# A change to a kernel

A Trainium2 kernel in Tile. Each change is traced through the code before it is run; then its result is given, and at the end why.

## The inputs

From the reference program:

~~~python
kernel_name = 'mk_decoder_postln_d4_seqx_r8_2b7f1e'
~~~

The reference program's inputs, by name, type and shape:

~~~text
x: float32 [8, 56, 256]
ctx_512: float32 [8, 1500, 64]
L0_attn_Wq: float32 [256, 2048]
L0_attn_Wk: float32 [256, 1024]
L0_attn_Wv: float32 [256, 1024]
L0_attn_Wg: float32 [256, 8]
L0_attn_Wc: float32 [2048, 256]
L0_attn_bc: float32 [256]
L0_xattn_Wq: float32 [2048, 256]
L0_xattn_w_kc_q: float32 [16, 128, 192]
L0_xattn_w_kc_kv: float32 [16, 128, 64]
L0_xattn_W_qr: float32 [16, 192, 64]
L0_xattn_W_kr: float32 [16, 64, 64]
L0_xattn_Wo: float32 [256, 2048]
L0_ffn_w_router: float32 [256, 128]
L0_ffn_w_gate: float32 [256, 1024]
L0_ffn_w_up: float32 [256, 1024]
L0_ffn_w_down: float32 [128, 256]
L0_ffn_amplitudes: float32 [128, 8, 2]
L0_ffn_expert_scale: float32 [128]
L0_ffn_shared_w_gate: float32 [256, 256]
L0_ffn_shared_w_up: float32 [256, 256]
L0_ffn_shared_w_down: float32 [256, 256]
L1_attn_q_weight: float32 [256, 256]
L1_attn_k_weight: float32 [256, 256]
L1_attn_v_weight: float32 [256, 256]
L1_attn_o_weight: float32 [256, 256]
L1_attn_q_bias: float32 [256]
L1_attn_k_bias: float32 [256]
L1_attn_v_bias: float32 [256]
L1_attn_o_bias: float32 [256]
L1_xattn_Wq: float32 [256, 256]
L1_xattn_Wkv_expand: float32 [512, 64]
L1_xattn_Wout: float32 [256, 256]
L1_ffn_router_w: float32 [16, 256]
L1_ffn_router_bias: float32 [16]
L1_ffn_Wu: float32 [16, 256, 128]
L1_ffn_Wg: float32 [16, 256, 128]
L1_ffn_Wd: float32 [16, 128, 256]
L1_ffn_Su: float32 [1, 256, 256]
L1_ffn_Sg: float32 [1, 256, 256]
L1_ffn_Sd: float32 [1, 256, 256]
L2_attn_q_w: float32 [256, 256]
L2_attn_kv_w: float32 [128, 256]
L2_attn_c_w: float32 [256, 256]
L2_xattn_Wq: float32 [2048, 256]
L2_xattn_w_kc_q: float32 [16, 128, 192]
L2_xattn_w_kc_kv: float32 [16, 128, 64]
L2_xattn_W_qr: float32 [16, 192, 64]
L2_xattn_W_kr: float32 [16, 64, 64]
L2_xattn_Wo: float32 [256, 2048]
L2_ffn_gate_w: float32 [8, 256]
L2_ffn_w_gate: float32 [8, 128, 256]
L2_ffn_w_up: float32 [8, 128, 256]
L2_ffn_w_down: float32 [8, 256, 128]
L2_ffn_sh_gate: float32 [256, 256]
L2_ffn_sh_up: float32 [256, 256]
L2_ffn_sh_down: float32 [256, 256]
L2_ffn_se_gate_w: float32 [1, 256]
L3_attn_norm_w: float32 [256]
L3_attn_wq: float32 [2048, 256]
L3_attn_wk: float32 [2048, 256]
L3_attn_wv: float32 [2048, 256]
L3_attn_wo: float32 [256, 2048]
L3_attn_qA: float32 [16, 256]
L3_attn_qB: float32 [2048, 16]
L3_attn_kA: float32 [16, 256]
L3_attn_kB: float32 [2048, 16]
L3_attn_vA: float32 [16, 256]
L3_attn_vB: float32 [2048, 16]
L3_attn_oA: float32 [16, 2048]
L3_attn_oB: float32 [256, 16]
L3_xattn_Wq: float32 [2048, 256]
L3_xattn_w_kc_q: float32 [16, 128, 192]
L3_xattn_w_kc_kv: float32 [16, 128, 64]
L3_xattn_W_qr: float32 [16, 192, 64]
L3_xattn_W_kr: float32 [16, 64, 64]
L3_xattn_Wo: float32 [256, 2048]
L3_ffn_router_w: float32 [8, 256]
L3_ffn_wg: float32 [8, 256, 176]
L3_ffn_wu: float32 [8, 256, 176]
L3_ffn_wd: float32 [8, 176, 256]
L3_ffn_sg: float32 [256, 352]
L3_ffn_su: float32 [256, 352]
L3_ffn_sd: float32 [352, 256]
~~~

## The kernel

This version passes the check below. Parts that the changes do not touch are left out, as marked.

~~~python
from contextlib import ExitStack, contextmanager, nullcontext
import numpy as np
import concourse.bass as bass
import concourse.tile as tile
from concourse import bass_isa, mybir
from concourse._compat import with_exitstack
F32 = mybir.dt.float32
BF16 = mybir.dt.bfloat16
U32 = mybir.dt.uint32
AF = mybir.ActivationFunctionType
ALU = mybir.AluOpType
AX = mybir.AxisListType
PSUM = bass.MemoryType.PSUM
NB, S, D = 8, 56, 256
T = NB * S
TT = 112
NT = T // TT
L, DC = 1500, 64
HL = L // 2
KB, NKB = 32, 47
KP = 24
# ... lines 22 to 35 left out
def _consts():
# ... lines 37 to 56 left out
    def tables(n, dim):
        inv = (f(1.0) / f(10000.0) ** (np.arange(0, dim, 2, dtype=f) / f(dim))).astype(f)
        ang = (np.arange(n, dtype=f)[:, None] * inv[None, :]).astype(f)
        return np.sin(ang).astype(f), np.cos(ang).astype(f)
# ... lines 61 to 66 left out
    parts["r2_sin"] = sin[:, pair].T * np.where(p % 2 == 0, -1.0, 1.0).astype(f)[:, None]
    half = 64
    theta = (f(1.0) / f(10000.0) ** (np.arange(half, dtype=f) / f(half))).astype(f)
    ang = (np.arange(S, dtype=f)[:, None] * theta[None, :]).astype(f)
    ang = np.concatenate([ang, ang], axis=-1)
    parts["r3_cos"] = np.cos(ang).astype(f).T
    parts["r3_sin"] = np.sin(ang).astype(f).T * np.where(p < half, -1.0, 1.0).astype(f)[:, None]
    cols, at = [], 0
# ... lines 75 to 80 left out
    sin, cos = (np.repeat(a, 2, axis=-1) for a in tables(L, DC))
    sin = sin * np.where(np.arange(DC) < DC // 2, -1.0, 1.0).astype(f)
    cos, sin = (np.tile(_blocks(a[None]), (4, 1)).reshape(128, 3, 1, -1) for a in (cos, sin))
    rope = np.concatenate([cos, sin], axis=2).reshape(128, -1)
    return np.concatenate(cols, axis=1).astype(f), rope.astype(f)
CONSTS, KV_ROPE = _consts()
def _spread(dk):
    i = np.arange(128) % 32
    head = i if dk == 8 else np.where(i < 16, i % 8 // 4 * 8 + i // 8 * 4 + i % 4, -1)
    return (head[:, None] == np.arange(D)[None, :] // dk).astype(np.float32)
# ... lines 91 to 93 left out
def _beside(*arrays):
    out = []
    for a in arrays:
        a = np.asarray(a)
        a = a.reshape(a.shape[0], -1)
        if a.shape[0] < 128:
            a = np.concatenate([a, np.zeros((128 - a.shape[0], a.shape[1]), a.dtype)])
        out.append(a)
    return np.ascontiguousarray(np.concatenate(out, axis=1))
# ... lines 103 to 105 left out
def _pack(i):
# ... lines 107 to 115 left out
    w["l0a_t"] = _beside(_rows(i[p + "Wg"]), np.broadcast_to(i[p + "bc"], (128, D)))
# ... lines 117 to 129 left out
        w[f"l{n}x_v"] = i[p + "w_kc_kv"].transpose(1, 0, 2).reshape(128, -1)
    p = "L0_ffn_"
    w["l0f_g"] = _groups(i[p + "w_gate"], 512)
    w["l0f_u"] = _groups(i[p + "w_up"], 512)
    w["l0f_1"] = _beside(_rows(i[p + "w_router"]), i[p + "w_down"], _rows(i[p + "shared_w_gate"]))
    w["l0f_2"] = _beside(_rows(i[p + "shared_w_up"]), _rows(i[p + "shared_w_down"]))
    w["l0f_t"] = _beside(i[p + "amplitudes"], i[p + "expert_scale"][:, None])
    p = "L1_attn_"
    names = [p + n + "_weight" for n in "qkvo"]
# ... lines 139 to 145 stand in the diff
    w["l1x_2"] = _beside(kv[:D].T, kv[D:].T, ctx[:, :S].transpose(2, 0, 1).reshape(DC, T))
    w["l1x_t"] = _spread(16)
    p = "L1_ffn_"
    for n, k in (("g", "Wu"), ("u", "Wg")):
        w[f"l1f_{n}"] = _groups(i[p + k].transpose(1, 0, 2).reshape(D, -1), 512)
    w["l1f_d"] = i[p + "Wd"].transpose(1, 0, 2).reshape(128, -1)
    w["l1f_1"] = _beside(_rows(i[p + "Su"][0]), _rows(i[p + "Sg"][0]))
    w["l1f_2"] = _beside(
# ... lines 154 to 160 left out
    w["l2a_1"] = _beside(*[_rows(a.T) for a in (q, swapped(q), k, swapped(k))])
    w["l2a_2"] = _beside(_rows(kv[64:].T), _rows(i[p + "c_w"].T), _spread(16))
# ... lines 163 to 166 left out
    w["l2f_1"] = _beside(_rows(i[p + "sh_gate"].T), _rows(i[p + "sh_up"].T))
    w["l2f_2"] = _beside(
# ... lines 169 to 173 left out
    w["l3a_o"] = _rows(i[p + "wo"].T)
    def lows(parts):
        low = np.zeros((4, 32, 3 * D), np.float32)
        for at, (narrow, wide, n) in zip(low, parts):
# ... lines 178 to 185 left out
    for n, k in (("g", "wg"), ("u", "wu")):
        own = i[p + k].transpose(1, 0, 2).reshape(D, -1)
        w[f"l3f_{n}"] = _groups(np.concatenate([own, i[p + "s" + n], np.zeros((D, 288), own.dtype)], axis=1), 512)
    down = np.concatenate([i[p + "wd"].reshape(-1, D), i[p + "sd"], np.zeros((32, D), np.float32)])
    w["l3f_d"] = _rows(down)
    w["l3f_e"] = (np.arange(96)[:, None] % 32 == np.arange(11 * 128)[None, :] // 176).astype(np.float32)
# ... lines 192 to 201 left out
class Decoder:
    def __init__(self, ctx, tc, ins, out):
        self.tc, self.nc, self.ins, self.out = tc, tc.nc, ins, out
        pool = lambda name, bufs, **k: ctx.enter_context(tc.tile_pool(name=name, bufs=bufs, **k))
# ... lines 206 to 210 left out
        nc.scalar.dma_start(self.C, ins["consts"])
        self.X = self.cpool.tile([TT, NT, D], F32, name="X")
        nc.sync.dma_start(self.X, ins["x"])
        self.xT = self.cpool.tile([128, 2, T], F32, name="xT")
        dram = pool("dram", 1, space=bass.MemoryType.DRAM)
        self.kv = dram.tile([NB * KB, KP * 2 * DC], F32, name="kv")
        self.kvT = dram.tile([NB, 128, KP * KB], F32, name="kvT")
        self.loaded = {}
        self.ident = self.const("ident")
        self.ones = self.const("ones")
        self.idb = self.cpool.tile([128, 128], BF16, name="idb")
        nc.vector.tensor_copy(self.idb, self.ident)
# ... lines 223 to 228 left out
    def const(self, name):
        at, rows, cols = CONST_COLS[name]
        return self.C[:rows, at : at + cols]
# ... lines 232 to 239 left out
    def bank2(self, name):
        return self.ps2.tile([128, 2, 512], F32, tag="ps2", name=name)
    def bank(self, name):
        if self.ps1 is None:
            return self.bank2(name)[:, 0, :]
        return self.ps1.tile([128, 512], F32, tag="ps1", name=name)
# ... lines 246 to 262 left out
    def fields(self, name, *cols):
        (t,), at, out = self.parts(name), 0, []
        for c in cols:
            out.append(t[:, at : at + c])
            at += c
        assert at == t.shape[1], (name, at, t.shape)
        return out
    def heads(self, name, n=128):
        parts = [t.rearrange("p (c m) -> p c m", c=2) for t in self.parts(name)]
        per = parts[0].shape[2] // n
# ... lines 273 to 275 left out
    def rowsets(self, name, n):
        parts = self.parts(name)
        per = parts[0].shape[1] // n
        return lambda j: parts[j // per][:, j % per * n : (j % per + 1) * n]
    def mm(self, out, terms, fixed=False):
        for n, (lhsT, rhs) in enumerate(terms):
            ins = self.nc.tensor.matmul(out, lhsT, rhs, start=n == 0, stop=n == len(terms) - 1)
            if fixed:
                self.tc.keep_in_program_order(ins)
    def ordered(self, call, *args, **kw):
        now = self.nc.cur_bb.bb.instructions
        old = len(now)
        call(*args, **kw)
        now = self.nc.cur_bb.bb.instructions
        assert len(now) > old
        for i in range(old, len(now)):
            before = next((x for x in reversed(now[:i]) if x.engine == now[i].engine), None)
            if before is not None:
                self.tc.add_manual_dep(
                    now[i], before.name, mybir.DependencyInfo(mybir.DependencyClass.NoSync, mybir.DependencyReason.DATA),
                    reason="order",
                )
# ... lines 298 to 304 left out
    def tok(self, t):
        return slice(t * TT, (t + 1) * TT)
    def transpose_x(self, src, dst, scale=None):
# ... lines 308 to 326 left out
    def finish(self, terms_of, twice=False, last=False, early=True, turn=True):
        mv = self.moments()
        for t in range(NT):
            self.add(mv, t, terms_of(t), twice)
            if early and t == NT - 2:
                self.norm(mv, range(NT - 1), last)
        groups = (range(NT - 1), range(NT - 1, NT)) if early else (range(NT),)
        self.norm(mv, groups[-1], last)
        if turn and not last:
            for tiles in groups:
                self.turn_x(tiles)
    def moments(self):
        return self.small.tile([TT, NT, 2], F32, tag="mv", name="mv")
    def add(self, mv, t, terms, twice=False):
        nc, X = self.nc, self.X
        ps = self.bank("ps_y")
# ... lines 343 to 350 left out
    def norm(self, mv, tiles, last=False):
        nc, X, of = self.nc, self.X, slice(tiles[0], tiles[-1] + 1)
# ... lines 353 to 357 left out
    def turn_x(self, tiles, ps=None):
        nc, of = self.nc, slice(tiles[0] * TT, (tiles[-1] + 1) * TT)
# ... lines 360 to 365 left out
    def expanded(self, pool, n):
        sel = pool.tile([n, n, 128], F32, name="sel")
        self.nc.vector.tensor_copy(sel, self.ident[:n, :n].unsqueeze(2).to_broadcast([n, n, 128]))
        return sel
    def expanded3(self, pool, n):
        sel = pool.tile([96, n, 128], BF16, bufs=1, name="sel3")
        self.nc.gpsimd.tensor_copy(sel, self.const("thirds")[:96, :n].unsqueeze(2).to_broadcast([96, n, 128]))
        return sel
    def context(self, pool):
# ... lines 375 to 386 left out
        def rotate(step):
            raw, turn = shaped(loaded[step]), shaped(pool.tile([128, n], F32, bufs=1, name="turn"))
# ... lines 389 to 395 left out
        def store(step):
            third, half = divmod(step, 2)
            own = loaded.pop(step)
            nc.gpsimd.dma_start(self.kv[half * 128 : (half + 1) * 128, third * n : (third + 1) * n], own)
            ps = self.bank2("ps_kvT")
            for j in range(KP // 3):
                ins = nc.tensor.transpose(ps[:, j // 4, j % 4 * 128 : (j % 4 + 1) * 128], own[:, j * 128 : (j + 1) * 128], self.ident)
# ... lines 403 to 415 left out
    def l0_attn(self):
        nc, tc, ident = self.nc, self.tc, self.ident
        wq, wk, wv = (self.heads(f"l0a_{n}") for n in "qkv")
# ... lines 419 to 421 left out
        xT = self.xT
        with tc.tile_pool(name="l0a", bufs=2) as pool, tc.tile_pool(name="ctx", bufs=2) as cpool:
            rotate, store = self.context(cpool)
            yT = pool.tile([128, 16, T], F32, bufs=1, name="yT")
            sel = self.expanded(pool, 8)
# ... lines 427 to 438 left out
            R = 64 + S
            def own(u):
                return slice(0, 64) if u == 0 else slice(64, R)
# ... lines 442 to 448 left out
            made, scored = {}, {}
            nc.gpsimd.tensor_tensor(self.X, self.X, bc[:TT].unsqueeze(1).to_broadcast([TT, NT, D]), ALU.add)
            def products(h):
# ... lines 452 to 456 left out
                kps = self.bank("ps_k")
# ... lines 458 to 481 left out
            def gather(h):
# ... lines 483 to 487 left out
                rec = pool.tile([128, 2, T], F32, name="rec")
# ... lines 489 to 547 left out
    def xattn(self, n):
        nc, tc = self.nc, self.tc
        qrT, krT = self.rowsets(f"l{n}x_r", 192), self.rowsets(f"l{n}x_k", DC)
        kckv, wo = self.rowsets(f"l{n}x_v", DC), self.rowsets(f"l{n}x_o", D)
        with tc.tile_pool(name="xa", bufs=1) as outer:
# ... lines 553 to 565 left out
        for half in range(2):
# ... lines 567 to 591 left out
        for odd, call in enumerate((self.nc.scalar.copy, self.nc.vector.tensor_copy)):
# ... lines 593 to 599 left out
        for odd in range(2):
# ... lines 601 to 608 left out
        xT = self.xT
        kcq = [a.rearrange("p (j k) -> p j k", j=8) for a in self.parts(f"l{n}x_c")]
        wq = [a.rearrange("p (j k m) -> p j k m", j=2, k=2) for a in self.parts(f"l{n}x_q")]
# ... lines 612 to 642 left out
        xT, nc = self.xT, self.nc
        wq, kcq = self.heads(f"l{n}x_q"), self.rowsets(f"l{n}x_c", 192)
# ... lines 645 to 648 left out
        def projected(h):
            ps = self.bank("ps_qh")
            self.mm(ps[:, :T], [(wq(c, h), xT[:, c, :]) for c in range(2)], fixed=True)
            qh = heads[h] = pool.tile([128, T], F32, name="qh")
            nc.scalar.copy(qh, ps[:, :T])
# ... lines 654 to 660 left out
            turn = pool.tile([96, 2, T], F32, name="turn")
# ... lines 662 to 691 left out
    def x_tiles(self, pool, P, qa, wm, kckv, wo, kvs, kvTs, rows_of, columns):
        nc = self.nc
        QL = HL // 2
        NI, NJ, CELL, do = 7, 6, 8 * KB, self.ordered
        mv = self.moments()
        sums, es, diags = {}, {}, {}
        sc4, acc = P[:, 0:4], P[:, 4:8]
# ... lines 699 to 702 left out
        num, other, rec = (pool.tile([128, 512], F32, name=name) for name in ("num", "other", "rec"))
# ... lines 704 to 719 left out
                    sums[b] = pool.tile([128, 8], F32, bufs=3, name="sums")
# ... lines 721 to 739 left out
        def gather(b, j, to=acc):
# ... lines 741 to 762 left out
        def kept(quarter):
            to = wm[:, 2 * quarter : 2 * quarter + 2, :].rearrange("p j (c n) -> p (j c) n", c=2)
# ... lines 765 to 773 left out
        def spread(b):
# ... lines 775 to 786 left out
        def spread_out(rec=rec):
            do(nc.scalar.copy, by_query(rec), by_quarter(acc[:, :, 256:384]))
        def half_of(to, odd, swap, of=acc, quarters=slice(0, 4)):
            mine, its = (slice(DC * o, DC * (o + 1)) for o in (odd, odd ^ swap))
# ... lines 791 to 794 left out
        def place(b, engine, odd, num=num, rec=rec):
# ... lines 796 to 886 left out
        for quarters in (slice(0, 2), slice(2, 4)):
            for odd in range(2):
                half_of(twin, odd, 1, sc4, quarters)
            for odd in range(2):
                mine = slice(DC * odd, DC * (odd + 1))
                a, c = (by_query(x[mine])[:, quarters] for x in (last, twin))
                do(nc.vector.tensor_tensor, a, c, by_quarter(sc4[mine, quarters, 96 * odd : 96 * odd + 128]), ALU.add)
        for odd in range(2):
            place(b, nc.vector, odd, last, inv)
        self.turn_x(range(t), acc[:, 0:2])
        x, ps = self.X[:, t, :], sc4[:TT, 0, 256:512]
# ... lines 898 to 903 left out
    def router(self, pool, w, n, k, eps=0.0, bias=None, best_of_scores=False):
        nc, xT, ident = self.nc, self.xT, self.ident
        small = lambda name, *shape: pool.tile([TT, *shape], F32, bufs=1, name=name)
        ps = self.bank("ps_lg")
# ... lines 908 to 951 left out
        ps = self.bank("ps_comb")
# ... lines 953 to 959 left out
        ps = self.bank2("ps_glu")
# ... lines 961 to 971 left out
    def l0_ffn(self):
# ... lines 973 to 976 left out
        amp, scale = self.fields("l0f_t", 16, 1)
        wr, sg, su, sd = (a.rearrange("p (c n) -> p c n", c=2) for a in (wr, sg, su, sd))
        with tc.tile_pool(name="l0f", bufs=2) as pool:
# ... lines 980 to 1004 left out
    def l1_ffn(self):
# ... lines 1006 to 1009 left out
        sd, wr, bias = self.fields("l1f_2", 512, 32, 16)
        wr, sg, su, sd = (a.rearrange("p (c n) -> p c n", c=2) for a in (wr, sg, su, sd))
        with tc.tile_pool(name="l1f", bufs=2) as pool:
            comb = self.router(pool, wr, 16, 2, bias=bias)
            sel = self.expanded3(pool, 16)
# ... lines 1015 to 1018 left out
            for e in range(16):
                self.glu(pool, h[:, e, :], lambda c: gate(c, e), lambda c: up(c, e), (sel[:, e, :], comb))
            self.finish(
                lambda t: [(h[:, 16 + j, self.tok(t)], sd[:, j, :]) for j in range(2)]
                + [(h[:, e, self.tok(t)], wd(e)) for e in range(16)]
            )
    def l2_ffn(self):
# ... lines 1026 to 1028 left out
        sg, su = self.fields("l2f_1", 512, 512)
        sd, wr, se = self.fields("l2f_2", 512, 16, 256)
        sg, su, sd, wr, se = (a.rearrange("p (c n) -> p c n", c=2) for a in (sg, su, sd, wr, se))
        with tc.tile_pool(name="l2f", bufs=2) as pool:
            comb = self.router(pool, wr, 8, 2)
            sel = self.expanded3(pool, 8)
            ps = self.bank("ps_se")
            self.mm(ps[:, :T], [(se[:, c, :], self.xT[:, c, :]) for c in range(2)])
# ... lines 1037 to 1039 left out
            for j in range(2):
                at = slice(j * 128, (j + 1) * 128)
                self.glu(pool, h[:, 8 + j, :], lambda c: sg[:, c, at], lambda c: su[:, c, at])
                nc.gpsimd.tensor_tensor(h[:, 8 + j, :], h[:, 8 + j, :], sig, ALU.mult)
            for e in range(8):
                self.glu(pool, h[:, e, :], lambda c: gate(c, e), lambda c: up(c, e), (sel[:, e, :], comb))
            self.finish(
                lambda t: [(h[:, 8 + j, self.tok(t)], sd[:, j, :]) for j in range(2)]
                + [(h[:, e, self.tok(t)], wd(e)) for e in range(8)],
                turn=False,
            )
    def l3_ffn(self):
# ... lines 1052 to 1054 left out
        (wr,) = self.fields("l3f_t", 16)
        wr = wr.rearrange("p (c n) -> p c n", c=2)
        with tc.tile_pool(name="l3f", bufs=2) as pool:
# ... lines 1058 to 1061 left out
            sel = lambda j: wide[:, j * 128 : (j + 1) * 128]
# ... lines 1063 to 1065 left out
            for j in (11, 12, 13, *range(11)):
                cut = lambda f: lambda c: f(c, j)[:, : rows(j)]
                self.glu(pool, h[: rows(j), j, :], cut(gate), cut(up), (sel(j), comb) if j < 11 else None)
            self.finish(
                lambda t: [(h[: rows(j), j, self.tok(t)], wd(j)[: rows(j)]) for j in (11, 12, 13, *range(11))], last=True
            )
    def softmax8(self, pool, ps, scale, sums):
# ... lines 1073 to 1078 left out
        nc.vector.tensor_tensor(e4, view, mx.unsqueeze(3).to_broadcast([TT, 2, 4, TT]), ALU.subtract)
        nc.scalar.activation(e, e, AF.Exp, scale=scale)
        nc.vector.tensor_reduce(sums, e, AX.X, ALU.add)
        return e
    def transposed8(self, pool, e):
        nc = self.nc
        ps = self.bank2("ps_pT")
        for j in range(8):
            nc.tensor.transpose(ps[:TT, j // 4, (j % 4) * TT : (j % 4 + 1) * TT], e[:, j, :], self.ident[:TT, :TT])
        eT = pool.tile([TT, 8, TT], F32, name="probT")
        nc.scalar.copy(eT.rearrange("p (u j) k -> p u (j k)", u=2), ps[:TT, :, :T])
        return eT
    def head_values(self, pool, terms, dk, groups=16):
        nc = self.nc
# ... lines 1093 to 1140 stand in the diff
        for e in E:
            nc.gpsimd.memset(e[:, :, S:], 0.0)
        sums = pool.tile([128, NT, 32], F32, bufs=1, name="sums")
# ... lines 1144 to 1150 stand in the diff
        def pe(*args, **kw):
            tc.keep_in_program_order(nc.tensor.matmul(*args, **kw))
        def scores(n):
            t, unit = units[n]
            ps = self.bank2("ps_s")
            if causal:
                for r in range(2):
                    pe(ps[:, r, :T], idb, later, start=True, stop=False)
            for c, at in ((unit, slice(0, T)),) if dk == 8 else ((0, slice(0, T // 2)), (1, slice(T // 2, T))):
                for r in range(2):
                    rows = slice(64 * r, 64 * r + 64)
                    for u in range(2):
                        pe(
                            ps[64 * u : 64 * u + 64, r, at], q[rows, c, 2 * t + u, :],
                            KX[rows, c, 2 * t + u].rearrange("p j s -> p (j s)"), start=not causal, stop=not causal or at.stop == T,
# ... lines 1166 to 1171 left out
            nc.vector.tensor_tensor(e4, view, mx.unsqueeze(3).to_broadcast([128, 2, 8, S]), ALU.subtract)
            nc.scalar.activation(e[:, :, :S], e[:, :, :S], AF.Exp, scale=scale)
            nc.vector.tensor_reduce(sums[:, t, 16 * unit : 16 * unit + 16], e[:, :, :S], AX.X, ALU.add)
        ets = {}
        def turned(n):
            e = E[n % 3].rearrange("p (j i) k -> p j (i k)", i=2)
            eT = ets[n] = pool.tile([128, 8, 2, S], F32, name="eT")
            for r in range(2):
                ps = self.bank("ps_eT")
                for j in range(4):
                    tc.keep_in_program_order(nc.tensor.transpose(ps[:, j * 128 : (j + 1) * 128], e[:, 4 * r + j, :], ident))
                of = ps.rearrange("p (j q) -> p j q", q=64)[:, :, :S]
                nc.scalar.copy(eT[:, 4 * r : 4 * r + 4].rearrange("p j u q -> p (j u) q"), of)
        def outputs(n):
            t, unit = units[n]
            eT = ets.pop(n)
            for u in range(2):
                b = 2 * t + u
                for j in range(8):
                    r = j // 4
                    if dk == 8:
                        c, group, of, first, last = unit, 2 * r + j % 4 // 2, 8 * unit + j, j % 2 == 0, j % 2 == 1
                    else:
                        c, group, first, last = j % 4 // 2, 2 * r + j % 2, True, True
                        of = 4 * c + group
                    pe(
# ... lines 1198 to 1223 stand in the diff
        r = pool.tile(list(s.shape), F32, bufs=1, name="r" + name)
        nc.vector.reciprocal(r, s)
        nc.vector.tensor_tensor(out, x, r.unsqueeze(2).to_broadcast(list(x.shape)), ALU.mult)
        nc.vector.tensor_scalar(out, out, ROUND, ROUND, ALU.add, ALU.subtract)
        nc.vector.tensor_scalar(out, out, 7.0, -8.0, ALU.min, ALU.max)
        nc.vector.tensor_tensor(out, out, s.unsqueeze(2).to_broadcast(list(x.shape)), ALU.mult)
    def decompose(self, pool, src, res):
        nc, ident = self.nc, self.ident
        G = T // 32
        tile_ = lambda name, *n: pool.tile([128, *n], F32, bufs=1, name=name)
        x = src.rearrange("p c (g k) -> p (c g) k", k=32)
        y = res.rearrange("p c (g k) -> p (c g) k", k=32)
        lo, mid, cmax = tile_("lo", 2 * G), tile_("mid", 2 * G), tile_("cmax", 2 * G)
        top_ = tile_("hi", 2 * G)
        nc.vector.tensor_reduce(top_, x, AX.X, ALU.max)
        nc.vector.tensor_reduce(lo, x, AX.X, ALU.min)
        nc.vector.tensor_tensor(mid, top_, lo, ALU.add)
        nc.vector.tensor_scalar_mul(mid, mid, 0.5)
        nc.vector.tensor_tensor(cmax, top_, mid, ALU.subtract)
        nc.vector.tensor_tensor(lo, mid, lo, ALU.subtract)
        nc.vector.tensor_tensor(cmax, cmax, lo, ALU.max)
        t1, top = tile_("t1", G), pool.tile([G, 1], F32, bufs=1, name="top")
        nc.vector.tensor_tensor(t1, cmax[:, :G], cmax[:, G:], ALU.max)
        ps = self.bank("ps_top")
        nc.tensor.transpose(ps[:G, :128], t1, ident)
        nc.vector.tensor_tensor(y, x, mid.unsqueeze(2).to_broadcast([128, 2 * G, 32]), ALU.subtract)
        nc.vector.tensor_reduce(top, ps[:G, :128], AX.X, ALU.max)
        ps = self.bank("ps_tmax")
        nc.tensor.transpose(ps[:, :G], top.to_broadcast([G, 128]), ident[:G, :G])
        tmax = tile_("tmax", 2, G)
        nc.vector.tensor_copy(tmax, ps[:, :G].unsqueeze(1).to_broadcast([128, 2, G]))
        tmax = tmax.rearrange("p c g -> p (c g)")
        f, over = tile_("f", 2 * G), tile_("over", 2 * G, 7)
        steps = self.const("doubling").unsqueeze(1).to_broadcast([128, 2 * G, 7])
        nc.vector.tensor_tensor(over, tmax.unsqueeze(2).to_broadcast([128, 2 * G, 7]), steps, ALU.mult)
        nc.vector.tensor_tensor(over, over, cmax.unsqueeze(2).to_broadcast([128, 2 * G, 7]), ALU.is_lt)
        nc.vector.tensor_tensor(over, over, steps, ALU.mult)
        nc.vector.tensor_reduce(f, over, AX.X, ALU.add)
        nc.vector.tensor_scalar_add(f, f, 2.0**-7)
        nc.vector.tensor_tensor(f, f, tmax, ALU.mult)
        nc.vector.tensor_scalar(f, f, 1.0 / 7.0, 1e-9, ALU.mult, ALU.max)
        self.qdq(pool, y, y, f, "x")
        return mid
    def l1_attn(self):
        nc, tc, ident = self.nc, self.tc, self.ident
        G = T // 32
        nat = [a.rearrange("p (a n) -> p a n", a=4) for a in self.parts("l1a_n")]
        wT_ = [a.rearrange("p (m c n) -> p m c n", m=2, c=2) for a in self.parts("l1a_w")]
# ... lines 1272 to 1277 stand in the diff
                s = wp.tile([128, 8], F32, name="ws")
                dq = wp.tile([128, 8, D], F32, name="dq")
                for k in range(2):
                    nc.vector.tensor_reduce(s[:, 4 * k : 4 * k + 4], nat[k], AX.X, ALU.max, apply_absolute_value=True)
                    self.behind(self.mark)
                nc.vector.tensor_scalar(s, s, 1.0 / 7.0, 1e-9, ALU.mult, ALU.max)
                for k in range(2):
                    self.qdq(wp, dq[:, 4 * k : 4 * k + 4, :], nat[k], s[:, 4 * k : 4 * k + 4], f"w{k}")
                for m in range(4):
                    ps = self.bank2("ps_dT")
                    for c in range(2):
                        for o in range(2):
                            nc.tensor.transpose(
                                ps[:, c, o * 128 : (o + 1) * 128], dq[:, 2 * m + o, c * 128 : (c + 1) * 128], ident
# ... lines 1292 to 1364 stand in the diff
        w4 = [a for two in w4 for a in two]
        wv, wo, spread = self.fields("l2a_2", 128, 512, D)
        wv, wo = (a.rearrange("p (c n) -> p c n", c=2) for a in (wv, wo))
        tab = [self.const(n).unsqueeze(1).to_broadcast([128, NB, S]) for n in ("r2_cos", "r2_sin")]
        with tc.tile_pool(name="l2a", bufs=2) as pool:
            view = lambda a: a.rearrange("p (b s) -> p b s", b=NB)
            q, k = self.head_queries(pool), pool.tile([128, 2, T], F32, bufs=1, name="k")
            for m in (1, 0):
                for o in range(2):
                    d = [pool.tile([128, T], F32, name=f"d{j}") for j in range(2)]
                    ps = self.bank2("ps_qk2")
                    for j in range(2):
                        at = slice(o * 128, (o + 1) * 128)
                        self.mm(ps[:, j, :T], [(w4[2 * m + j][:, c, at], xT[:, c, :]) for c in range(2)])
# ... lines 1379 to 1390 stand in the diff
        low = [(a[:, : 2 * D], a[:, 2 * D :]) for a in self.parts("l3a_l") + self.parts("l3a_lo")]
        (nw,) = self.fields("l3a_t", 2)
        R = 64 + S
        def own(u):
            return slice(0, 64) if u == 0 else slice(64, R)
        def cols(b):
            return slice(b * S, b * S + (64 if b % 2 == 0 else S))
        def pe(*args, **kw):
            tc.keep_in_program_order(nc.tensor.matmul(*args, **kw))
        def summed(out, terms):
            for n, (lhsT, rhs) in enumerate(terms):
                pe(out, lhsT, rhs, start=n == 0, stop=n == len(terms) - 1)
        def merged(group, half, two, double=True):
            wide, narrow = low[group]
            parts = (2 * two, 2 * two + 1)
            if double:
                ps = self.bank2("ps_low")
                banks = [ps[:, n, :] for n in range(2)]
            else:
                banks = [self.bank("ps_low1") for _ in range(2)]
            for j in range(2 if group == 3 else 1):
                for part, bank in zip(parts, banks):
                    rows = slice(32 * part, 32 * part + 16)
                    if group == 3:
                        at = slice(j * D, (j + 1) * D)
                        terms = [(wide[rows, (2 * half + j) * 128 : (2 * half + j + 1) * 128], narrow[rows])]
                    else:
                        at = slice(0, 512)
                        terms = [(narrow[rows, half * 128 : (half + 1) * 128], wide[rows])]
                    self.mm(bank[:, at], terms, fixed=True)
            def added():
                for part, bank in zip(parts, banks):
                    k, n = ("o", part) if group == 3 else LOWS[group][part]
                    to = w[k][n][:, half * 512 : (half + 1) * 512]
                    self.ordered(nc.vector.scalar_tensor_tensor, to, bank, 1.0 / 16.0, to, ALU.mult, ALU.add)
# ... lines 1426 to 1428 left out
        with tc.tile_pool(name="l3a", bufs=2) as pool:
            yT = pool.tile([128, 16, T], F32, bufs=1, name="yT")
            hT = pool.tile([128, 2, T], F32, bufs=1, name="hT")
            V = pool.tile([128, NB, 8, 128], F32, bufs=1, name="V")
            E = [pool.tile([128, NT, 2, 64], F32, bufs=1, name=f"E{n}") for n in range(2)]
# ... lines 1434 to 1436 left out
            with tc.tile_pool(name="l3n", bufs=1) as np_:
# ... lines 1438 to 1448 left out
                self.transpose_x(hx, hT, scale=nw)
            cos4 = self.const("r3_cos").unsqueeze(1).unsqueeze(1).to_broadcast([128, 2, NB, S])
            sin = self.const("r3_sin").unsqueeze(1).to_broadcast([128, 2 * NB, S])
            qks, soft, ets = {}, {}, {}
            def products(h, later=False):
                ps = self.bank2("ps_qk3")
                for j, k in enumerate("qk"):
                    summed(ps[:, j, :T], [(head(k, c, h), hT[:, c, :]) for c in range(2)])
                sw = pool.tile([128, 2, T], F32, name="sw")
                nc.scalar.copy(sw[:64], ps[64:, :, :T])
                nc.scalar.copy(sw[64:], ps[:64, :, :T])
                qk = qks[h] = pool.tile([128, 2, T], F32, bufs=4, name="qk3")
                def rotated():
                    view = lambda a: a.rearrange("p j (b s) -> p j b s", b=NB)
                    flat = sw.rearrange("p j (b s) -> p (j b) s", b=NB)
                    for args in ((view(qk), view(ps[:, :, :T]), cos4), (flat, flat, sin)):
                        if later:
                            self.ordered(nc.vector.tensor_tensor, *args, ALU.mult)
                        else:
                            nc.vector.tensor_tensor(*args, ALU.mult)
# ... lines 1469 to 1472 left out
            def values(b):
                ps = self.bank2("ps_v3")
                for part in range(4):
                    wv = w["v"][part].rearrange("p (c x y n) -> p c x y n", c=2, x=2, y=2)
                    for i in range(2):
                        rows, at = (own(0), cols(b)) if i == 0 and b % 2 == 0 else (slice(64 * i, 64 * i + S), slice(b * S, b * S + S))
                        summed(ps[rows, part // 2, part % 2 * D : (part % 2 + 1) * D], [(hT[:, c, at], wv[:, c, :, i, :]) for c in range(2)])
                to = V[:, b].rearrange("p (z x) n -> p z (x n)", z=2)
                if b % 2 == 0:
                    nc.scalar.copy(to[:R], ps[:R])
                else:
                    nc.scalar.copy(to[:S], ps[:S])
                    nc.vector.tensor_copy(to[64:R], ps[64:R])
            def scores(n):
# ... lines 1487 to 1498 left out
                mx, sums = pool.tile([128, 8], F32, name="mx3"), pool.tile([128, 8], F32, name="sums3")
# ... lines 1500 to 1506 left out
            def turned(n):
                ps = self.bank("ps_eT")
                for t in range(NT):
                    of = E[n % 2][:R, t].rearrange("p i k -> p (i k)")
                    tc.keep_in_program_order(nc.tensor.transpose(ps[:, t * 128 : t * 128 + R], of, ident[:R, :R]))
                eT = ets[n] = pool.tile([128, NT, 2, S], F32, name="eT3")
                of = ps.rearrange("p (t u q) -> p (t u) q", u=2, q=64)[:, :, :S]
# ... lines 1514 to 1549 left out
            wo = lambda h: w["o"][h // 4][:, h % 4 * D : (h % 4 + 1) * D]
# ... lines 1551 to 1582 left out
def kernel(**inputs):
# ... lines 1584 to 1587 left out
    ins = {k: nc.dram_tensor(f"in_{k}", a.shape, mybir.dt.from_np(a.dtype), kind="ExternalInput").ap() for k, a in arrays.items()}
# ... lines 1589 to 1593 left out
~~~

## The check

Each version is built for the chip and then run in the instruction-level simulator with its race detector on. The run must end, and the outputs must be finite and agree with the reference within bounds. A version can fail by a data race, a semaphore race, a deadlock, NaN or inf, wrong values, a read of memory that it has not written, or a refusal by the build. The simulator fills memory that was never written with NaN and refuses most reads of bytes that still belong to an earlier tile. Tile gives a tile its slot at its first write; tiles of one tag take their slots in the order in which the code first writes them, while other ready work may be reordered; a deadlock over slots is found when the kernel is built.

## Change 1, to the kernel above

~~~diff
--- before.py
+++ after.py
@@ -139,7 +139,7 @@
     w["l1a_n"] = _beside(*[_rows(i[n]) for n in names])
     w["l1a_w"] = _beside(*[_rows(i[n].T) for n in names])
     w["l1a_b"] = np.concatenate([i[p + n + "_bias"] for n in "qkvo"])[None, :]
-    w["l1a_s"] = _beside(_spread(8), (np.arange(T)[None, :] // 32 == np.arange(T // 32)[:, None]).astype(np.float32))
+    w["l1a_s"] = _beside(_spread(8), (np.arange(T)[None, :] // 32 == np.arange(128)[:, None] % 32).astype(np.float32))
     p = "L1_xattn_"
     kv = i[p + "Wkv_expand"]
     w["l1x_1"] = _beside(_rows(i[p + "Wq"].T), _rows(i[p + "Wout"].T))
@@ -1093,48 +1093,51 @@
         n, per = groups * dk // 2, 4
         VX = pool.tile([128, NB, 128 // dk, 32], F32, bufs=1, name="VX")
         nc.gpsimd.memset(VX, 0.0)
-        for g in range(NB // per):
+        def made(g):
+            if g * per >= NB:
+                return VX
             ps = self.bank("ps_v")
             for i in range(per):
                 both = [terms(g * per + i, odd) for odd in range(2)]
                 for k in range(len(both[0])):
                     for odd in range(2):
                         lhsT, rhs = both[odd][k]
-                        nc.tensor.matmul(
+                        ins = nc.tensor.matmul(
                             ps[odd * 64 : odd * 64 + S, i * n : (i + 1) * n], lhsT, rhs,
                             start=k == 0, stop=k == len(both[0]) - 1,
                         )
+                        self.tc.keep_in_program_order(ins)
             for odd in range(2):
                 rows = slice(odd * 64, odd * 64 + S)
-                copy = nc.vector.tensor_copy if odd else nc.scalar.copy
                 to, of = VX[rows, g * per : (g + 1) * per], ps[rows, : per * n]
                 if dk == 8:
                     to = to.rearrange("p b (x y) n -> p (b x) y n", y=2)
                     of = of.rearrange("p (z y n) -> p z y n", y=2, n=8)
                     for y in range(2):
                         at = 16 * y + 8 * odd
-                        copy(to[:, :, y, at : at + 8], of[:, :, y, :])
+                        nc.scalar.copy(to[:, :, y, at : at + 8], of[:, :, y, :])
                 else:
                     same = 16 // groups
                     to = to.rearrange("p b (x y) n -> p (b x) y n", y=same)[:, :, :, 16 * odd : 16 * odd + 16]
                     of = of.rearrange("p (z n) -> p z n", n=16).unsqueeze(2).to_broadcast([S, per * groups // 2, same, 16])
-                    copy(to, of)
-        return VX
-    def head_keys(self, pool, k, dk):
-        nc, n = self.nc, 64 // dk
+                    nc.scalar.copy(to, of)
+            return VX
+        return made
+    def head_keys(self, pool, dk):
+        n = 64 // dk
         KX = pool.tile([128, 2, NB, n, S], F32, bufs=1, name="KX")
-        hm = self.const(f"hm{dk}").unsqueeze(1).unsqueeze(3).to_broadcast([128, NB // 2, n, S])
-        for half in range(2):
-            bs = slice(half * NB // 2, (half + 1) * NB // 2)
-            for c in range(2):
-                of = k[:, c, :].rearrange("p (b s) -> p b s", s=S)[:, bs].unsqueeze(2).to_broadcast([128, NB // 2, n, S])
-                (nc.gpsimd if half else nc.vector).tensor_tensor(KX[:, c, bs], of, hm, ALU.mult)
-        return KX
+        hm = self.const(f"hm{dk}").unsqueeze(1).unsqueeze(3).to_broadcast([128, 2, n, S])
+        def made(unit, of_, engine):
+            t, cs = (unit // 2, (unit % 2,)) if dk == 8 else (unit, range(2))
+            for c in cs:
+                of = of_(c).rearrange("p (b s) -> p b s", s=S)[:, 2 * t : 2 * t + 2]
+                engine.tensor_tensor(KX[:, c, 2 * t : 2 * t + 2], of.unsqueeze(2).to_broadcast([128, 2, n, S]), hm, ALU.mult)
+        return KX, made
     def head_queries(self, pool):
         q = pool.tile([128, 2, NB, 64], F32, bufs=1, name="qP")
         self.nc.gpsimd.memset(q[:, :, :, S:], 0.0)
         return q
-    def small_heads(self, pool, q, KX, VX, dk, causal, scale, spread, oT):
+    def small_heads(self, pool, q, KX, keys, values, dk, causal, scale, spread, oT):
         nc, tc, ident = self.nc, self.tc, self.ident
         units = [(t, c) for t in range(NT) for c in range(2 if dk == 8 else 1)]
         E = [pool.tile([128, 16, 64], F32, bufs=1, name=f"E{n}") for n in range(3)]
@@ -1144,7 +1147,6 @@
         if dk == 16:
             nc.gpsimd.memset(sums[:, :, 16:], 1.0)
         acc = self.psa.tile([128, 2, 512], F32, name="ps_o")
-        num = pool.tile([128, 2, T], F32, bufs=1, name="num")
         if causal:
             idb = self.idb
             later = self.masks["m_later"].unsqueeze(1).to_broadcast([128, 8, S])
@@ -1198,26 +1200,34 @@
                         acc[32 * group : 32 * group + 32, c, b * S : (b + 1) * S], VX[:, b, of, :], eT[:, j, u, :],
                         start=first, stop=last,
                     )
+        per = len(units) // NT
+        keys(0)
         scores(0)
         for n in range(len(units)):
             if n + 1 < len(units):
+                if not n:
+                    keys(1)
                 scores(n + 1)
+            if n < 2:
+                VX = values(n)
             turned(n)
             if n:
                 outputs(n - 1)
+            if n + 2 < len(units):
+                keys(n + 2)
+            if n % per == per - 1:
+                nc.vector.reciprocal(sums[:, n // per], sums[:, n // per])
         outputs(len(units) - 1)
-        rec = sums.rearrange("p t i -> p (t i)")
-        nc.vector.reciprocal(rec, rec)
+        num = pool.tile([128, 2, T], F32, bufs=1, name="num")
+        nc.scalar.copy(num, acc[:, :, :T])
         ps = self.bank("ps_rec")
-        nc.tensor.transpose(ps[:, :128], rec, ident)
-        recT = pool.tile([128, NT, 2, S], F32, bufs=1, name="recT")
-        of = ps[:, :128].rearrange("p (u q) -> p u q", u=2)[:, :, :S]
         for t in range(NT):
-            nc.vector.tensor_scalar_mul(recT[:, t], of, self.const("blocks")[:, t : t + 1])
-        nc.scalar.copy(num, acc[:, :, :T])
+            tc.keep_in_program_order(nc.tensor.transpose(ps[:32, t * 128 : (t + 1) * 128], sums[:, t], ident))
+        recT = pool.tile([32, NT * 2, S], F32, bufs=1, name="recT")
+        nc.vector.tensor_copy(recT, ps[:32].rearrange("p (u q) -> p u q", q=64)[:, :, :S])
         for c in range(2):
             ps = self.bank("ps_den")
-            self.mm(ps[:, :T], [(spread[:, c * 128 : (c + 1) * 128], recT.rearrange("p t u q -> p (t u q)"))])
+            self.mm(ps[:, :T], [(spread[:32, c * 128 : (c + 1) * 128], recT.rearrange("p u q -> p (u q)"))])
             nc.vector.tensor_tensor(oT[:, c, :], ps[:, :T], num[:, c, :], ALU.mult)
     def qdq(self, pool, out, x, s, name):
         nc = self.nc
@@ -1272,6 +1282,8 @@
         wT = lambda m, c: wT_[m // 2][:, m % 2, c, :]
         (bias,) = self.parts("l1a_b")
         spread, sel = self.fields("l1a_s", D, T)
+        self.l1x = ExitStack()
+        self.l1x_pool = self.l1x.enter_context(tc.tile_pool(name="l1x", bufs=2))
         with tc.tile_pool(name="l1a", bufs=2) as pool:
             dT = pool.tile([128, 4, 2, D], F32, bufs=1, name="dT")
             with tc.tile_pool(name="l1w", bufs=1) as wp:
@@ -1292,73 +1304,95 @@
                             )
                     nc.scalar.copy(dT[:, m], ps[:, :, :D])
             res = pool.tile([128, 2, T], F32, bufs=1, name="res")
-            def middles(mid, first, n):
-                out = pool.tile([128, n, D], F32, bufs=1, name="gb")
-                nc.gpsimd.memset(out, 0.0)
+            def middles(mid, ms):
+                out = pool.tile([128, D], F32, bufs=1, name="gb")
                 ps = self.bank2("ps_gb")
-                for j in range(n):
-                    self.mm(
-                        ps[:G, j // 2, j % 2 * D : (j % 2 + 1) * D],
-                        [(mid[:, c * G : (c + 1) * G], wT(first + j, c)) for c in range(2)]
-                        + [(self.ones[:1, :G], bias[:, (first + j) * D : (first + j + 1) * D])],
-                        fixed=True,
-                    )
-                for j in range(0, n, 2):
-                    m = min(2, n - j)
-                    nc.scalar.copy(out[:G, j : j + m, :].rearrange("p j n -> p (j n)"), ps[:G, j // 2, : m * D])
-                return out
+                banks = [ps[:, 0], ps[:, 1], self.bank("ps_gb1") if len(ms) > 2 else None]
+                for k in range(3):
+                    for j, m in enumerate(ms):
+                        of = bias[:, m * D : (m + 1) * D]
+                        lhsT, rhs = (self.ones[:1, :G], of) if k == 2 else (mid[:, k * G : (k + 1) * G], wT(m, k))
+                        self.ordered(nc.tensor.matmul, banks[j][32 * j : 32 * j + G, :D], lhsT, rhs, start=k == 0, stop=k == 2)
+                for j in range(len(ms)):
+                    nc.scalar.copy(out[32 * j : 32 * j + G], banks[j][32 * j : 32 * j + G, :D])
+                return lambda j: (out[32 * j : 32 * j + G], sel[32 * j : 32 * j + G])
             mid = self.decompose(pool, self.xT, res)
-            gb = middles(mid, 0, 3)
             q, k = self.head_queries(pool), pool.tile([128, 2, T], F32, bufs=1, name="k")
-            for m in (1, 0):
-                ps = self.bank2("ps_q1")
-                for o in range(2):
-                    at = slice(o * 128, (o + 1) * 128)
-                    self.mm(ps[:, o, :T], [(dT[:, m, c, at], res[:, c, :]) for c in range(2)] + [(gb[:, m, at], sel)])
-                    if m:
-                        nc.scalar.copy(k[:, o, :], ps[:, o, :T])
-                    else:
-                        nc.scalar.copy(q[:, o, :, :S], ps[:, o, :T].rearrange("p (b s) -> p b s", s=S))
-            KX = self.head_keys(pool, k, 8)
+            gb = middles(mid, (1, 0, 2))
+            KX, made = self.head_keys(pool, 8)
+            def projected(j, m, o):
+                ps, at, (mine, sel_) = self.bank("ps_q1"), slice(o * 128, (o + 1) * 128), gb(j)
+                self.mm(ps[:, :T], [(dT[:, m, c, at], res[:, c, :]) for c in range(2)] + [(mine[:, at], sel_)], fixed=True)
+                if j:
+                    nc.scalar.copy(q[:, o, :, :S], ps[:, :T].rearrange("p (b s) -> p b s", s=S))
+                return ps
+            def keyed(o):
+                ps = projected(0, 1, o)
+                made(o, lambda c: ps[:, :T], nc.vector)
+                nc.scalar.copy(k[:, o, :], ps[:, :T])
+            def keys(n):
+                if n == 0:
+                    keyed(0)
+                    projected(1, 0, 0)
+                    keyed(1)
+                    for m in (2, 4, 6):
+                        made(m, lambda c: k[:, c, :], nc.gpsimd)
+                elif n == 1:
+                    projected(1, 0, 1)
+                elif n % 2:
+                    made(n, lambda c: k[:, c, :], nc.vector)
             def value_terms(b, odd):
                 at = slice(b * S, (b + 1) * S)
                 own = lambda a: a.rearrange("p (x y n) -> p x y n", y=2, n=8)[:, :, odd, :]
-                return [(res[:, c, at], own(dT[:, 2, c, :])) for c in range(2)] + [(sel[:, at], own(gb[:, 2, :]))]
-            VX = self.head_values(pool, value_terms, 8, 32)
+                mine, sel_ = gb(2)
+                return [(res[:, c, at], own(dT[:, 2, c, :])) for c in range(2)] + [(sel_[:, at], own(mine))]
+            values = self.head_values(pool, value_terms, 8, 32)
             oT = pool.tile([128, 2, T], F32, bufs=1, name="oT1")
-            self.small_heads(pool, q, KX, VX, 8, False, 8.0**-0.5, spread, oT)
+            self.small_heads(pool, q, KX, keys, values, 8, False, 8.0**-0.5, spread, oT)
+            self.l1x_context()
             res2 = pool.tile([128, 2, T], F32, bufs=1, tag="res", name="res2")
             mid = self.decompose(pool, oT, res2)
-            gb2 = middles(mid, 3, 1)
+            mine, sel_ = middles(mid, (3,))(0)
             self.finish(
                 early=False,
-                terms_of=lambda t: [(res2[:, c, self.tok(t)], dT[:, 3, c, :]) for c in range(2)] + [(sel[:, self.tok(t)], gb2[:, 0, :])]
+                terms_of=lambda t: [(res2[:, c, self.tok(t)], dT[:, 3, c, :]) for c in range(2)] + [(sel_[:, self.tok(t)], mine)]
             )
+    def l1x_context(self):
+        nc, pool = self.nc, self.l1x_pool
+        wk, wv, cT = self.fields("l1x_2", D, D, T)
+        k = pool.tile([128, 2, T], F32, bufs=1, name="k")
+        ps = self.bank2("ps_k")
+        for o in range(2):
+            self.mm(ps[:, o, :T], [(wk[:DC, o * 128 : (o + 1) * 128], cT[:DC, :])], fixed=True)
+        nc.scalar.copy(k, ps[:, :, :T])
+        def value_terms(b, odd):
+            own = wv[:DC, :].rearrange("p (x y n) -> p x y n", y=2, n=16)[:, :, odd, :]
+            return [(cT[:DC, b * S : (b + 1) * S], own)]
+        values = self.head_values(pool, value_terms, 16)
+        for g in range(2):
+            values(g)
+        self.l1x_made = k, values
     def l1_xattn(self):
-        nc, tc, xT = self.nc, self.tc, self.xT
+        nc, xT = self.nc, self.xT
         wq, wo = self.fields("l1x_1", 512, 512)
-        wk, wv, cT = self.fields("l1x_2", D, D, T)
         wq, wo = (a.rearrange("p (c n) -> p c n", c=2) for a in (wq, wo))
         (spread,) = self.fields("l1x_t", D)
-        with tc.tile_pool(name="l1x", bufs=2) as pool:
+        with self.l1x, self.tc.tile_pool(name="l1q", bufs=2) as pool:
+            k, values = self.l1x_made
+            KX, made = self.head_keys(pool, 16)
+            for n in range(NT):
+                made(n, lambda c: k[:, c, :], nc.vector)
             q = self.head_queries(pool)
-            k = pool.tile([128, 2, T], F32, bufs=1, name="k")
-            qps, kps = self.bank2("ps_q"), self.bank2("ps_k")
-            for o in range(2):
-                self.mm(kps[:, o, :T], [(wk[:DC, o * 128 : (o + 1) * 128], cT[:DC, :])])
-            nc.scalar.copy(k, kps[:, :, :T])
-            KX = self.head_keys(pool, k, 16)
-            def value_terms(b, odd):
-                own = wv[:DC, :].rearrange("p (x y n) -> p x y n", y=2, n=16)[:, :, odd, :]
-                return [(cT[:DC, b * S : (b + 1) * S], own)]
-            VX = self.head_values(pool, value_terms, 16)
+            ps = self.bank2("ps_q")
             for o in range(2):
                 at = slice(o * 128, (o + 1) * 128)
-                self.mm(qps[:, o, :T], [(wq[:, c, at], xT[:, c, :]) for c in range(2)])
-                nc.scalar.copy(q[:, o, :, :S], qps[:, o, :T].rearrange("p (b s) -> p b s", s=S))
-            oT = pool.tile([128, 2, T], F32, bufs=1, name="oT")
-            self.small_heads(pool, q, KX, VX, 16, True, 0.25, spread, oT)
-            self.finish(lambda t: [(oT[:, c, self.tok(t)], wo[:, c, :]) for c in range(2)], early=False)
+                self.mm(ps[:, o, :T], [(wq[:, c, at], xT[:, c, :]) for c in range(2)], fixed=True)
+                nc.scalar.copy(q[:, o, :, :S], ps[:, o, :T].rearrange("p (b s) -> p b s", s=S))
+            self.headed(pool, q, KX, lambda n: None, lambda n: values(2), spread, wo)
+    def headed(self, pool, q, KX, keys, values, spread, wo, **kw):
+        oT = pool.tile([128, 2, T], F32, bufs=1, name="oT")
+        self.small_heads(pool, q, KX, keys, values, 16, True, 0.25, spread, oT)
+        self.finish(lambda t: [(oT[:, c, self.tok(t)], wo[:, c, :]) for c in range(2)], early=False, **kw)
     def l2_attn(self):
         nc, tc, xT = self.nc, self.tc, self.xT
         w4 = [self.heads_of(a) for a in self.parts("l2a_1")]
@@ -1379,12 +1413,13 @@
                         nc.vector.tensor_tensor(view(d[j]), view(ps[:, j, :T]), tab[j], ALU.mult)
                     to = view(k[:, o, :]) if m else q[:, o, :, :S]
                     nc.gpsimd.tensor_tensor(to, view(d[0]), view(d[1]), ALU.add)
-            KX = self.head_keys(pool, k, 16)
+            KX, made = self.head_keys(pool, 16)
+            for n in range(NT):
+                made(n, lambda c: k[:, c, :], nc.gpsimd if n > 1 else nc.vector)
+            keys = lambda n: None
             terms = lambda b, odd: [(xT[:, c, b * S : (b + 1) * S], wv[:, c, :]) for c in range(2)]
-            VX = self.head_values(pool, terms, 16, 8)
-            oT = pool.tile([128, 2, T], F32, bufs=1, name="oT2")
-            self.small_heads(pool, q, KX, VX, 16, True, 0.25, spread, oT)
-            self.finish(lambda t: [(oT[:, c, self.tok(t)], wo[:, c, :]) for c in range(2)], early=False, turn=False)
+            values = self.head_values(pool, terms, 16, 8)
+            self.headed(pool, q, KX, keys, values, spread, wo, turn=False)
     def l3_attn(self):
         nc, tc, ident, X = self.nc, self.tc, self.ident, self.X
         w = {n: self.parts(f"l3a_{n}") for n in "qkvo"}
~~~

### Trace

1. Hunks in order.
- `l1a_s`: `sel` now has 128 rows, with the block selector repeated by `% 32`.
- `head_values` becomes the closure `made(g)`; its "ps_v" matmuls are kept in order and all copies go to ScalarE.
- `head_keys` becomes `made(unit, of_, engine)`, which writes two batches of `KX`.
- `small_heads` takes `keys` and `values`; `num` is allocated later.
- The main loop interleaves `keys`, `values` and a per-`t` reciprocal. The tail uses four transposes into `ps[:32]`, `recT` [32, 8, 56] and `spread[:32]`.
- `l1_attn` opens pool "l1x" before "l1a".
- `middles` writes to partitions `32*j` over three banks and drops the memset. New are `projected`, `keyed`, `keys` and `l1x_context`.
- `l1_xattn` adds pool "l1q" and `headed`; `l2_attn` is adapted.

2. Does `sel` match `middles`? G = 448/32 = 14. Row 32j+g of `sel` marks tokens with token//32 == g, for j = 0..3. `out[32j:32j+14]` is written by `nc.scalar.copy` and read only as `out[32*j : 32*j+G]`, so the dropped memset covered rows that are no longer read. With `ms = (1, 0, 2)`, j=0 is k, j=1 is q and j=2 is v. This agrees with `projected(0, 1, o)`, `projected(1, 0, o)` and `gb(2)`. Both operands of the selector matmul start at partition 0, 32 or 64.

3. Accumulation in `middles`. The three groups interleave over k, each with its own `start=k == 0`. They sit in `ps[:, 0]`, `ps[:, 1]` and "ps_gb1", which are three banks, at partitions 0, 32 and 64. No start flag clears another group's bits. For `ms=(3,)` only `ps[:, 0]` is written, and the value is read as `middles(mid, (3,))(0)`. The second "gb" tile (bufs=1) waits for the readers of the first; the last of these is `values(1)` at n=1.

4. Mixed contraction heights. `projected` adds two K=128 matmuls and one K=14 matmul at rows 0 or 32 into one bank. The value groups add K=14 at rows 64. The Trainium skill, "PSUM — Partial Sum Buffer", says that TensorE writes from different row tiles of one tiling mode into one bank and quadrant collide.
- In `projected`, each call has its own `self.bank("ps_q1")` tile and a single short matmul.
- In "ps_v", every short matmul uses rows 64..77; odd 0 and odd 1 differ only in output partitions, 0 and 64.
- In `finish`, the short term is always at rows 0..13.

No PSUM tile therefore receives two different short row tiles. A short tile beside a full-height matmul shares array rows with it.

5. Coverage of `KX` for dk=8. Units 0..7 map to (t = n//2, c = n%2).
- `keys(0)` runs `keyed(0)` and `keyed(1)`, which call `made(0)` (t=0, c=0) and `made(1)` (t=0, c=1) from `ps` on VectorE, a legal PSUM reader with one PSUM input.
- Units 2, 4 and 6 run on GpSimd from `k[:, 0]` in SBUF, already copied in `keyed(0)`.
- The loop calls `keys(n+2)` for n = 0..5, that is 2..7. Even values do nothing; 3, 5 and 7 are made at n = 1, 3 and 5, ahead of `scores(3)`, `scores(5)` and `scores(7)` at n = 2, 4 and 6.

All eight slices are written before they are read.

6. Queries. `q[:, 0]` comes from `projected(1, 0, 0)` before `scores(0)`. `q[:, 1]` comes from `keys(1)`, which `if not n: keys(1)` places ahead of `scores(1)`. In `keyed`, VectorE and ScalarE read the same `ps` tile, and Tile serialises same-bank pairs of engines within a tensor.

7. Values. `values(0)` at n=0 writes batches 0..3 and `values(1)` at n=1 writes batches 4..7. `outputs(0)` first runs at n=1, after `VX = values(n)` has bound the name in the enclosing scope. For dk=8, n = 32·8/2 = 128 and 4·128 = 512 columns fill one bank. In `l1_xattn`, `values(2)` has 2·4 >= 8 and returns the `VX` filled in `l1x_context`.

8. Is the reciprocal taken on finished sums? The lines after 1166 that define `e` are partly left out, but the printed reduce into `sums` lies inside `scores`.
- dk=8, per=2: at n=1 `sums[:, 0]` is inverted, after `scores(0)` and `scores(1)`. At n=7 `sums[:, 3]` follows `scores(7)`, issued at n=6.
- dk=16, per=1: `sums[:, n]` is inverted after `scores(n)`; columns 16..31 hold the memset 1.0.

Each t is inverted exactly once.

9. New denominator layout. The old transpose gave partition t·32+i, masked by "blocks", against a `spread` periodic in `arange(128) % 32`. The new transposes give `ps[i, t*128 + 64u + q]`. The view `(u q), q=64` over 512 columns has 8 groups (t, u); cut to 56 it matches `recT` [32, 8, 56], and flattened it is 448 = T columns in batch order 2t+u. `spread[:32]` holds the same head map. The four transposes write disjoint columns, and nothing accumulates. All 512 columns on 32 partitions are written, and both matmul operands start at partition 0.

10. PSUM slots. The bufs of `ps1` and `ps2`, and whether `ps1` is None here, are in lines left out. The question is whether a tile needs a slot while one is held by a reader that depends on a later matmul. `middles` holds one "ps2" and one further tile at once; if `bank` falls back to `bank2`, two "ps2" slots are needed. The old `l1_xattn` named `qps` and `kps` together but could use them in turn, so it does not fix the count. In the loop, "ps_v", "ps_q1" and "ps_eT" are released by ScalarE or VectorE copies that depend only on earlier matmuls. `turned(0)` depends on the softmax of `scores(0)`, which precedes it in TensorE order. The printed lines form no cycle.

11. Pools. "l1x" opens before "l1a" and outlives it. `with self.l1x, ... "l1q"` closes "l1q" first and then "l1x", which is stack order. "l1x" holds `k` (896·4 = 3584 B) and `VX` (8·8·32·4 = 8192 B), about 11.5 KiB per partition during `l1_attn`. Against that, `gb` shrinks from 3 KiB to 1 KiB and `recT` keeps its size. The SBUF total cannot be formed, since the weight pools are left out. `l1x_2` is now fetched inside `l1_attn`; the slot policy of `parts` is left out as well.

12. `l1x_context` reads only `wk`, `wv` and `cT`, which are inputs that do not depend on `X`. Its copy `ps[:, :, :T]` covers what the two matmuls wrote. In `l2_attn`, `made(0..3)` covers t = 0..3 for both c from SBUF `k`, which GpSimd may read. `oT` is written for both c before `finish`.

13. Weighing. No printed line yields a fault. The open items are SBUF space, weight slots and PSUM slot counts, all set in omitted lines. The riskiest new access is the unzeroed "gb" tile with the short matmuls at rows 32 and 64. It is closed by the return line slicing `out` and `sel` to `32*j : 32*j+G`, and by one PSUM tile per `projected` call. The forecast is a pass.

Verdict before the run: it passes the check (chance of passing: 66 in 100).

### Result

The version passed the check.

## Why change 1 passed

A near version read memory that it had not written, or went out of bounds:

~~~text
RuntimeError: Attempt to read data for sbuf tensor KX_4185 (id: 368) accessed memory that's potentially conflicting with
  - kv2_3527 (line 681, id: 292)
~~~

From that version to this one:

~~~diff
--- before.py
+++ after.py
@@ -1214,6 +1214,6 @@
             if n:
                 outputs(n - 1)
-            if n and n + 1 < len(units):
-                keys(n + 1)
+            if n + 2 < len(units):
+                keys(n + 2)
             if n % per == per - 1:
                 nc.vector.reciprocal(sums[:, n // per], sums[:, n // per])
~~~

The weakest place is `KX` in `l1_attn`, which is now filled unit by unit while `scores` already reads it. With dk=8 there are 8 units, and unit n is (t = n//2, c = n%2). `keys(0)` writes units 0, 1, 2, 4 and 6. Units 3, 5 and 7 are written only by `elif n % 2: made(n, ...)`.

Each trip but the last issues `scores(n + 1)` at its top, so unit n+1 must be made before that call; a call at the bottom of the trip has to make it in an earlier trip. `if n + 2 < len(units): keys(n + 2)` does that: units 3, 5 and 7 are made at n = 1, 3 and 5 and read at n = 2, 4 and 6.

The near version calls `keys(n + 1)` at the bottom of the trip. At n=2, `scores(3)` reads `KX[rows, 1, 2]` and `KX[rows, 1, 3]` before `keys(3)` stands in the code. Those bytes still belong to an earlier tile, which fits the message: `KX_4185` conflicting with `kv2_3527`. The message names no slice; unit 3 is likely, as the first in program order.

The rule comes from the check and the message: most reads of bytes that still belong to an earlier tile are refused. The order of write and read comes from the code. With dk=16, `keys` is `lambda n: None`, and all of `KX` is made beforehand.

The trace in hindsight. Step 5 decided it: its count of units 3, 5 and 7, made one trip before their `scores`, is right. Step 13 ranked "gb" as the riskiest access, while the near version broke on `KX`.

Step 4 is false in "every short matmul uses rows 64..77": the "ps_v" matmuls of `l1x_context` read `cT[:DC]`, rows 0..63. Each "ps_v" tile still receives at most one short row range. Step 4 is also false in "No PSUM tile therefore receives two different short row tiles": "ps_s" in `scores` receives rows 0..63 and rows 64..127, each in its own bank `r`, as it did before the change.

Steps 8, 10 and 11 rested partly on left-out lines. The result settles SBUF space, weight slots and PSUM slot counts, since the kernel was built and ran. Step 4's remark on a short matmul beside a full-height one in a bank is not run on a chip.

To carry over. When a tile that was filled in one block is split into pieces made inside a pipelined loop, list for each piece the trip and the position in the trip of its write and of its first read. A reader that runs ahead by one at the top of the trip needs a writer at the bottom to run ahead by two.
